# Reordering the prologue of the attention phase (weight split, first projections, weight bounds, second layernorm group) and the tail of the chunk loop

A Trainium2 kernel in raw Bass, reviewed for correctness before it was run.

## The reference

~~~python
import numpy as np
import jax
import jax.numpy as jnp
def _softmax(x, axis=-1):
    return jax.nn.softmax(x, axis=axis)
def _gelu(x):
    return jax.nn.gelu(x, approximate=True)
def _silu(x):
    return jax.nn.silu(x)
def _sigmoid(x):
    return jax.nn.sigmoid(x)
def _layernorm(x, axis=-1, eps=1e-05):
    m = jnp.mean(x, axis=axis, keepdims=True)
    v = jnp.var(x, axis=axis, keepdims=True)
    return (x - m) / jnp.sqrt(v + eps)
def _scatter_add(tgt, idx, src, axis=0):
    return tgt.at[idx].add(src)
def _segment_sum(src, seg, n):
    return jax.ops.segment_sum(src, seg, n)
kernel_name = 'mk_seq_preln_d1_jaxref_r2_d8caa2'
def setup_inputs(seed: int=0):
    np.random.seed(seed)
    _w = jnp.asarray
    def _L0_attn_setup():
        import jax, jax.numpy as jnp
        import numpy as np
        EMBED_DIM = 512
        NUM_HEADS = 16
        HEAD_DIM = EMBED_DIM // NUM_HEADS
        FEATURE_EPS = 1e-06
        DEN_EPS = 1e-06
        key = jax.random.key(seed)
        k_x, k_qw, k_qb, k_ow, k_ob = jax.random.split(key, 5)
        b, l = (2, 1024)
        x = jax.random.normal(k_x, (b, l, EMBED_DIM), dtype=jnp.float32)
        s = 1.0 / np.sqrt(EMBED_DIM)
        qkv_w = jax.random.uniform(k_qw, (3 * EMBED_DIM, EMBED_DIM), minval=-s, maxval=s, dtype=jnp.float32)
        qkv_b = jax.random.uniform(k_qb, (3 * EMBED_DIM,), minval=-s, maxval=s, dtype=jnp.float32)
        out_w = jax.random.uniform(k_ow, (EMBED_DIM, EMBED_DIM), minval=-s, maxval=s, dtype=jnp.float32)
        out_b = jax.random.uniform(k_ob, (EMBED_DIM,), minval=-s, maxval=s, dtype=jnp.float32)
        return {'x': x, 'qkv_w': qkv_w, 'qkv_b': qkv_b, 'out_w': out_w, 'out_b': out_b}
    _L0_attn_in = _L0_attn_setup()
    def _L0_ffn_setup():
        import jax, jax.numpy as jnp
        import numpy as np
        EPS = 1e-05
        key = jax.random.key(seed)
        kx, kw, kb = jax.random.split(key, 3)
        B, S, K, N = (8, 4096, 512, 512)
        x = jax.random.normal(kx, (B, S, K), dtype=jnp.float32)
        W = jax.random.normal(kw, (N, K), dtype=jnp.float32) * 0.02
        weight_scale = jnp.maximum(jnp.max(jnp.abs(W), axis=1, keepdims=True) / 127.0, EPS)
        weight_int8 = jnp.clip(jnp.round(W / weight_scale), -128, 127).astype(jnp.int8)
        bias = jax.random.normal(kb, (N,), dtype=jnp.float32) * 0.01
        return {'x': x, 'weight_int8': weight_int8, 'weight_scale': weight_scale, 'bias': bias}
    _L0_ffn_in = _L0_ffn_setup()
    _d = {'L0_attn_x': _L0_attn_in['x'], 'L0_attn_qkv_w': _L0_attn_in['qkv_w'], 'L0_attn_qkv_b': _L0_attn_in['qkv_b'], 'L0_attn_out_w': _L0_attn_in['out_w'], 'L0_attn_out_b': _L0_attn_in['out_b'], 'L0_ffn_weight_int8': _L0_ffn_in['weight_int8'], 'L0_ffn_weight_scale': _L0_ffn_in['weight_scale'], 'L0_ffn_bias': _L0_ffn_in['bias']}
    _x0 = _d['L0_attn_x']
    _d['L0_attn_x'] = jax.random.normal(jax.random.fold_in(jax.random.key(seed), 1), (8, 1024, 512), dtype=_x0.dtype)
    del _x0
    return _d
def reference(L0_attn_x, L0_attn_qkv_w, L0_attn_qkv_b, L0_attn_out_w, L0_attn_out_b, L0_ffn_weight_int8, L0_ffn_weight_scale, L0_ffn_bias):
    def _L0_attn_ref(x, qkv_w, qkv_b, out_w, out_b):
        import jax, jax.numpy as jnp
        import numpy as np
        EMBED_DIM = 512
        NUM_HEADS = 16
        HEAD_DIM = EMBED_DIM // NUM_HEADS
        FEATURE_EPS = 1e-06
        DEN_EPS = 1e-06
        b, l, e = x.shape
        qkv = (x @ qkv_w.T + qkv_b).reshape(b, l, 3, NUM_HEADS, HEAD_DIM)
        qkv = jnp.transpose(qkv, (2, 0, 3, 1, 4))
        q, k, v = (qkv[0], qkv[1], qkv[2])
        q = jax.nn.relu(q) + FEATURE_EPS
        k = jax.nn.relu(k) + FEATURE_EPS
        kv = jnp.cumsum(jnp.einsum('bhld,bhle->bhlde', k, v), axis=2)
        k_cum = jnp.cumsum(k, axis=2)
        num = jnp.einsum('bhld,bhlde->bhle', q, kv)
        den = jnp.maximum(jnp.einsum('bhld,bhld->bhl', q, k_cum)[..., None], DEN_EPS)
        out = num / den
        out = jnp.transpose(out, (0, 2, 1, 3)).reshape(b, l, e)
        return out @ out_w.T + out_b
    def _L0_ffn_ref(x, weight_int8, weight_scale, bias):
        import jax, jax.numpy as jnp
        import numpy as np
        EPS = 1e-05
        B, S, K = x.shape
        x2 = x.reshape(-1, K)
        x_scale = jnp.maximum(jnp.abs(x2).max() / 127.0, EPS)
        x_int8 = jnp.clip(jnp.round(x2 / x_scale), -128, 127).astype(jnp.int8)
        acc_i32 = jax.lax.dot_general(x_int8, weight_int8.T, dimension_numbers=(((1,), (0,)), ((), ())), preferred_element_type=jnp.int32)
        out = acc_i32.astype(jnp.float32) * x_scale * weight_scale.T
        out = out + bias
        return out.reshape(B, S, -1)
    x = L0_attn_x
    x = x + _L0_attn_ref(_layernorm(x, axis=-1), L0_attn_qkv_w, L0_attn_qkv_b, L0_attn_out_w, L0_attn_out_b)
    x = x + _L0_ffn_ref(_layernorm(x, axis=-1), L0_ffn_weight_int8, L0_ffn_weight_scale, L0_ffn_bias)
    return x
_drawn_inputs = setup_inputs
def setup_inputs(seed=0):
    import zlib
    import numpy as np
    out = dict(_drawn_inputs(seed))
    spreads = {}
    factors = {'L0_attn_qkv_b': 3.677, 'L0_ffn_bias': 6.282}
    for name, (base, spread) in spreads.items():
        noise = np.random.default_rng([zlib.crc32(name.encode()), seed]).standard_normal(out[name].shape)
        drawn = base * np.exp(spread * noise) if base else spread * noise
        out[name] = jnp.asarray(drawn.astype(out[name].dtype))
    for name, factor in factors.items():
        out[name] = (out[name] * factor).astype(out[name].dtype)
    return out
~~~

## The kernel before

This version passed the check below.

Parts that the change does not touch are left out, as marked.

~~~python
from contextlib import ExitStack
import numpy as np
import concourse.bass as bass
from concourse import mybir
ALU = mybir.AluOpType
ACT = mybir.ActivationFunctionType
AX = mybir.AxisListType
F32 = mybir.dt.float32
F32R = mybir.dt.float32r
BF16 = mybir.dt.bfloat16
F16 = mybir.dt.float16
I8 = mybir.dt.int8
I32 = mybir.dt.int32
P = 128
LN_EPS = 1e-05
FEATURE_EPS = 1e-06
DEN_EPS = 1e-06
SCALE_EPS = 1e-05
INT8_MAX = 127.0
SMALLEST = 1e-30
EXPONENT_BITS = 0x7F800000
ROUND_MAGIC = 12582912.0
def build(nc, x, qkv_wt, qkv_b, qk_b, out_wt, out_b, ffn_wt, ffn_scale, ffn_bias, out):
    B, L, E = x.shape
    HEADS = 16
    D = E // HEADS
    EC = E // P
    CHUNK = P
    CB = L // CHUNK
    GROUP = 2
    GT = GROUP * CHUNK
    N = B * CB
    HG = HEADS // 4
    QK = 2 * HG
    VW = D + 1
    HB = HEADS // 2
    AHEAD = 2 * GROUP
    LN_STEPS = 5
    POWER_STEPS = 8
    x_t = x.rearrange("b (c p) e -> (b c) p e", p=P)
    out_t = out.rearrange("b (c p) e -> (b c) p e", p=P)
    x1_spill = nc.dram_tensor("x1_spill", (N, P, E), F32, kind="Internal").ap()
    def tile_of(dram, n):
        return dram[n] if isinstance(n, int) else dram[bass.ds(n, 1)].rearrange("a p e -> (a p) e")
    with ExitStack() as top:
        def sem(name):
            return top.enter_context(nc.semaphore(name))
        def buf(stack, name, shape, dt=F32):
            return stack.enter_context(nc.sbuf_tensor(name, shape, dt))
# ... lines 50 to 57 left out
        consts_loaded = [sem(f"const_loaded{i}") for i in range(7)]
        pool_consts = sem("pool_consts")
        bias_ready = sem("bias_ready")
        w_hi_done = sem("w_hi_done")
        w_lo_done = sem("w_lo_done")
        ffn_w_ready = sem("ffn_w_ready")
        x_loaded = [sem(f"x_loaded{i}") for i in range(CB)]
        x1_stored = [sem(f"x1_stored{i}") for i in range(CB)]
        ln_stats = sem("ln_stats")
        ln_mv = sem("ln_mv")
        ln_var = sem("ln_var")
        ln_sqrt = sem("ln_sqrt")
        ln_step = sem("ln_step")
        xn_ready = sem("xn_ready")
        xb_ready = sem("xb_ready")
        xt_ready = sem("xt_ready")
        xt_hi_done = sem("xt_hi_done")
        xt_lo_done = sem("xt_lo_done")
        qk_ready = sem("qk_ready")
        qk_done = sem("qk_done")
        v_ready = sem("v_ready")
        v_done = sem("v_done")
        sc_ready = sem("sc_ready")
        sc_copied = sem("sc_copied")
        sc_low = sem("sc_low")
        masked = sem("masked")
        v_hi_done = sem("v_hi_done")
        v_lo_done = sem("v_lo_done")
        bias_row_loaded = sem("bias_row_loaded")
        squares_ready = sem("squares_ready")
        sums_ready = sem("sums_ready")
        sums_read = sem("sums_read")
        bounds_ready = sem("bounds_ready")
        power_step = sem("power_step")
        kn_ready = sem("kn_ready")
        kn_copied = sem("kn_copied")
        o_ready = sem("o_ready")
        den_ready = sem("den_ready")
        rden_ready = sem("rden_ready")
        attn_ready = sem("attn_ready")
        st_ready = sem("st_ready")
        s_updated = sem("s_updated")
        at_ready = sem("at_ready")
        at_hi_done = sem("at_hi_done")
        at_lo_done = sem("at_lo_done")
        op_ready = sem("op_ready")
        x1_ready = sem("x1_ready")
        stats2_ready = sem("stats2_ready")
        x1_read = sem("x1_read")
        mv2_ready = sem("mv2_ready")
        batch_stats = sem("batch_stats")
        def upto(b, c, per=1, k=None):
            return (b * CB + c) * per + (per if k is None else k)
        def upto_inner(b, c, per=1, k=None):
            return (b * (CB - 1) + c) * per + (per if k is None else k)
        def batches(eng, body):
            body(0, True, False)
            with eng.Fori(1, B - 1) as b:
                body(b, False, False)
            body(B - 1, False, True)
        with ExitStack() as one:
            w_hi = buf(one, "w_hi", [P, EC, 3 * E], F32R)
            w_lo = buf(one, "w_lo", [P, EC, 3 * E], F32R)
            wo_hi = buf(one, "wo_hi", [P, EC, E], F32R)
            wo_lo = buf(one, "wo_lo", [P, EC, E], F32R)
            stage = buf(one, "stage", [P, 2, 3 * E])
            qk_bias = buf(one, "qk_bias", [P, QK])
            qk_bias_eps = buf(one, "qk_bias_eps", [P, QK])
            v_bias = buf(one, "v_bias", [P, E])
            o_bias = buf(one, "o_bias", [P, E])
# ... lines 128 to 165 left out
            at_lo = buf(one, "at_lo", [P, EC, P], F32R)
            stats2 = buf(one, "stats2", [P, 6])
            recent_stats = buf(one, "recent_stats", [P, CB, 4])
            def bank(name, shape):
                return one.enter_context(nc.psum_tensor(name, shape, F32))
            unit = bank("unit", [P, 2, 512])
            sc = bank("sc", [P, 2, HG, CHUNK])
            o = bank("o", [P, 2, 512])
            st = bank("st", [P, 512])
            misc = bank("misc", [P, 512])
            UNITS = [[("xt", 0)] + [("qk", i) for i in range(6)],
                     [("xt", 1), ("qk", 6), ("qk", 7), ("v", 0), ("v", 1)]]
            order = UNITS[0] + UNITS[1]
            unit_bank = {u: n % 2 for n, u in enumerate(order)}
            assert len(order) % 2 == 0
            sum_banks = [o[:, 0, :], o[:, 1, :], st[:, :]]
            block = one.enter_context(nc.Block())
            @block.sync
            def _(sp):
                def load_x(c):
                    sp.dma_start(xs[:, c, :], x_t[c]).then_inc(x_loaded[c], 16)
                load_x(0)
                load_x(1)
                for i in range(EC):
                    if i >= 2:
                        sp.wait_ge(w_lo_done, i - 1)
                    sp.dma_start(stage[:, i % 2, :], qkv_wt[i * P:(i + 1) * P, :]).then_inc(w_loaded[i % 2], 16)
                for c in range(2, CB):
                    load_x(c)
                for h in range(2):
                    sp.wait_ge(w_lo_done, EC - 1 + h)
                    sp.dma_start(stage[:, h, 0:2 * E].rearrange("p (c n) -> p c n", c=2),
                                 out_wt[2 * h * P:2 * (h + 1) * P, :].rearrange("(c p) n -> p c n", p=P)
                                 ).then_inc(w_loaded[h], 16)
                def store_x1(b, c):
                    sp.wait_ge(x1_ready, upto(b, c))
                    sp.dma_start(tile_of(x1_spill, b * CB + c), xs[:, c % CB, :]).then_inc(x1_stored[c % CB], 16)
                def body(b, first, last):
                    for c in range(CB):
                        if first and c == 0:
                            continue
                        store_x1(b, c - 1)
                        if last and c > 0:
                            continue
                        p = (c - 1) % CB
                        sp.wait_ge(x1_stored[p], (b if c == 0 else b + 1) * 16)
                        sp.wait_ge(x1_read, upto(b, c - 1))
                        sp.dma_start(xs[:, p, :], tile_of(x_t, b * CB + (c - 1 + CB))).then_inc(x_loaded[p], 16)
                batches(sp, body)
                store_x1(B - 1, CB - 1)
                for c in range(CB):
                    sp.wait_ge(x1_stored[c], 16 * B)
            @block.gpsimd
            def _(pool):
                pool.memset(ident[:, :], 0.0).then_inc(pool_consts, 1)
                pool.memset(state[:, :, :, :], 0.0).then_inc(pool_consts, 1)
                pool.memset(v1[:, :, :, :, :], 1.0).then_inc(pool_consts, 1)
                pool.memset(ones_bf[:, :], 1.0).then_inc(pool_consts, 1)
                pool.wait_ge(pool_consts, 4)
                pool.affine_select(out=ident[:, :], in_=ident[:, :], compare_op=ALU.not_equal, fill=1.0,
                                   base=0, pattern=[[-1, P]], channel_multiplier=1).then_inc(pool_consts, 1)
                def add_bias(b, c):
                    pool.wait_ge(xn_ready, upto(b, c))
# ... lines 229 to 232 left out
                def body(b, first, last):
                    for c in range(CB):
                        for r in range(4):
                            pool.wait_ge(sc_low, upto(b, c, 4, r + 1))
                            pool.nop(nofuse=True)
                            for am in (am_hi, am_lo):
                                ins = pool.affine_select(out=am[:, r, :, :], in_=am[:, r, :, :], compare_op=ALU.is_ge,
# ... lines 240 to 246 left out
            def _(pe):
                last_user = [None, None]
                def take_bank(b, kind, c, i):
                    n = unit_bank[(kind, c % GROUP if kind == "xt" else i)]
                    if last_user[n]:
                        was, wc, wi = last_user[n]
                        if was == "xt":
                            pe.wait_ge(xt_lo_done, upto(b, wc))
                        elif was == "qk":
                            pe.wait_ge(qk_done, upto(b, wc, QK // GROUP, wi + 1))
                        else:
                            pe.wait_ge(v_done, upto(b, wc))
# ... lines 259 to 266 left out
                def project_qk(b, g, i):
                    f = ((i + HG) % QK) * P
                    dst = take_bank(b, "qk", GROUP * g, i)
                    if i == 0:
                        pe.wait_ge(xt_lo_done, upto(b, GROUP * g + 1))
                    terms = [(k, wp, xp) for k in range(EC) for wp, xp in ((w_hi, xt_hi), (w_hi, xt_lo), (w_lo, xt_hi))]
                    for n, (k, wp, xp) in enumerate(terms):
                        mm = pe.matmul(dst[:, 0:GT], wp[:, k, f:f + P], xp[:, g % 2, k, :],
                                       start=(n == 0), stop=(n == len(terms) - 1))
                    mm.then_inc(qk_ready, 1)
                def project_v(b, g, j):
                    dst = take_bank(b, "v", GROUP * g + j, j)
                    terms = [(k, wp, xp) for k in range(EC) for wp, xp in ((w_hi, xt_hi), (w_lo, xt_hi), (w_hi, xt_lo))]
                    for n, (k, wp, xp) in enumerate(terms):
                        mm = pe.matmul(dst, xp[:, g % 2, k, j * P:(j + 1) * P], wp[:, k, 2 * E:3 * E],
                                       start=(n == 0), stop=(n == len(terms) - 1))
                    mm.then_inc(v_ready, 1)
                def project(b, g, u):
                    (project_qk if u[0] == "qk" else project_v)(b, g, u[1])
                def place(c):
                    return (c // GROUP) % 2, slice(c % GROUP * P, (c % GROUP + 1) * P)
                def scores(b, c, r, first):
                    par, at = place(c)
                    if r == 0:
                        pe.wait_ge(qk_done, upto(b, c - c % GROUP, QK // GROUP, QK))
                    if not (first and c == 0 and r < 2):
                        pe.wait_ge(sc_low, upto(b, c, 4, r - 1))
                    for g in range(HG):
                        mm = pe.matmul(sc[:, r % 2, g, :], k_t[D * r:D * (r + 1), par, g, at],
                                       q_t[D * r:D * (r + 1), par, g, at], start=True, stop=True)
                    mm.then_inc(sc_ready, 1)
                def transpose_attn(b, c):
# ... lines 299 to 305 left out
                def project_out(b, c):
                    pe.wait_ge(at_lo_done, upto(b, c))
                    terms = [(k, wp, xp) for k in range(EC) for wp, xp in ((wo_hi, at_hi), (wo_lo, at_hi), (wo_hi, at_lo))]
                    for n, (k, wp, xp) in enumerate(terms):
                        mm = pe.matmul(misc[:, :], xp[:, k, :], wp[:, k, :], start=(n == 0), stop=(n == len(terms) - 1))
                    mm.then_inc(op_ready, 1)
                def transpose_keys(b, c, first):
# ... lines 313 to 318 left out
                def outputs(b, c, half, first):
# ... lines 320 to 322 left out
                    if half == 0:
                        pe.wait_ge(v_lo_done, upto(b, c))
                        pe.wait_ge(masked, upto(b, c, 4))
                    clear = True
                    if c > 0:
                        pe.wait_ge(s_updated, upto_inner(b, c - 1, 2, half + 1))
                        for i in range(2):
                            g = 2 * half + i
                            pe.matmul(o[:, half, i * 4 * VW:(i + 1) * 4 * VW], q_t[:, par, g, at],
                                      state[:, g, :, :].rearrange("p h w -> p (h w)"),
                                      start=clear, stop=False, skip_group_check=True)
                            clear = False
                    for n in range(HB):
                        h = half * HB + n
                        for am, vp in ((am_hi, v_hi), (am_hi, v_lo), (am_lo, v_hi)):
                            mm = pe.matmul(o[:, half, n * VW:(n + 1) * VW], am[:, h % 4, h // 4, :],
                                           vp[:, par, c % GROUP, h, :], start=clear,
                                           stop=(n == HB - 1 and am is am_lo), skip_group_check=True)
                            clear = False
                    mm.then_inc(o_ready, 1)
                def keys_values(b, c, half, first):
# ... lines 344 to 348 left out
                    for i in range(2):
                        g = 2 * half + i
                        mm = pe.matmul(st[:, i * 4 * VW:(i + 1) * 4 * VW], kn[:, g, :],
                                       v1[:, par, c % GROUP, 4 * g:4 * g + 4, :].rearrange("p h w -> p (h w)"),
                                       start=True, stop=True)
                    mm.then_inc(st_ready, 1)
                pe.wait_ge(pool_consts, 5)
                for c in range(GROUP):
                    transpose_x(0, c)
                for i in range(EC + 1):
                    pe.wait_ge(squares_ready, i + 1)
                    rows = P if i < EC else 1
                    for n, dst in enumerate(sum_banks):
                        mm = pe.matmul(dst, ones_bf[0:rows, :], squares[0:rows, i % 2, n * E:(n + 1) * E],
                                       start=(i == 0), stop=(i == EC), skip_group_check=True)
                    mm.then_inc(sums_ready, 1)
                pe.wait_ge(w_lo_done, EC)
                for j in range(GROUP):
                    for u in UNITS[j][1:]:
                        project(0, 0, u)
                for c in range(GROUP, AHEAD):
                    transpose_x(0, c)
                def body(b, first, last):
                    if not first:
                        last_user[:] = [("v", j, j) for j in range(2)]
                    for c in range(CB):
                        g = c // GROUP + 1
                        todo = [] if last and g >= CB // GROUP else UNITS[c % GROUP][1:]
                        def projections(n):
                            for u in todo[:n]:
                                project(b, g, u)
                            del todo[:n]
                        todo = list(todo)
                        if not (last and c >= CB - AHEAD):
                            transpose_x(b, c + AHEAD)
                        scores(b, c, 0, first)
                        scores(b, c, 1, first)
                        if not (first and c == 0):
                            transpose_attn(b, c - 1)
                        projections(2)
                        scores(b, c, 2, first)
                        scores(b, c, 3, first)
                        if not (first and c == 0):
                            project_out(b, c - 1)
                        projections(1)
                        if c < CB - 1:
                            transpose_keys(b, c, first)
                        outputs(b, c, 0, first)
                        if c % GROUP == 0:
                            projections(1)
                        outputs(b, c, 1, first)
                        if c < CB - 1:
                            keys_values(b, c, 0, first)
                        projections(1)
                        if c < CB - 1:
                            keys_values(b, c, 1, first)
                        projections(len(todo))
                batches(pe, body)
                transpose_attn(B - 1, CB - 1)
                project_out(B - 1, CB - 1)
            @block.scalar
            def _(act):
                consts = [(qk_bias[:, :], qk_b),
                          (v_bias[:, :], qkv_b[2 * E:3 * E].partition_broadcast(P)),
                          (o_bias[:, :], out_b.partition_broadcast(P)),
                          (bias_row[0:1, :], qkv_b.rearrange("(a n) -> a n", a=1)),
                          (dq_row[:, :], ffn_scale.rearrange("n a -> (n a)").partition_broadcast(P)),
                          (fb_row[:, :], ffn_bias.partition_broadcast(P)),
                          (ffn_i8[:, :, :], ffn_wt.rearrange("(c p) n -> p c n", p=P))]
                for s, (dst, src) in zip(consts_loaded, consts):
                    act.dma_start(dst, src).then_inc(s, 16)
                def ln_root(b, g):
                    act.wait_ge(ln_var, b * (CB // GROUP) + g + 1)
                    act.activation(sq[:, :], ve[:, :], ACT.Sqrt).then_inc(ln_sqrt, 1)
                def split_x(b, c):
                    act.wait_ge(xt_ready, upto(b, c))
                    act.activation(xt_hi[:, (c // GROUP) % 2, :, c % GROUP * P:(c % GROUP + 1) * P],
                                   unit[:, unit_bank[("xt", c % GROUP)], :].rearrange("p (c n) -> p c n", c=EC),
                                   ACT.Copy).then_inc(xt_hi_done, 1)
                def split_values(b, c):
                    act.wait_ge(v_done, upto(b, c))
                    act.activation(v_hi[:, (c // GROUP) % 2, c % GROUP, :, :], v1[:, (c // GROUP) % 2, c % GROUP, :, :],
                                   ACT.Copy).then_inc(v_hi_done, 1)
                def copy_scores(b, c, r, first):
                    if r == 0 and not (first and c == 0):
                        act.wait_ge(o_ready, upto(b, c - 1, 2))
                    act.wait_ge(sc_ready, upto(b, c, 4, r + 1))
                    act.activation(am_hi[:, r, :, :], sc[:, r % 2, :, :], ACT.Copy, scale=a_scale[:, 0:1]).then_inc(sc_copied, 1)
                def split_attn(b, c):
                    act.wait_ge(at_ready, upto(b, c))
                    act.activation(at_hi[:, :, :], misc[:, :].rearrange("p (c n) -> p c n", c=EC),
                                   ACT.Copy).then_inc(at_hi_done, 1)
                ln_root(0, 0)
                for c in range(GROUP):
                    split_x(0, c)
                for i in range(EC):
                    act.wait_ge(w_loaded[i % 2], 16 * (i // 2 + 1))
                    if i >= 2:
                        act.wait_ge(sums_ready, i - 1)
                    act.activation(squares[:, i % 2, :], stage[:, i % 2, :], ACT.Square).then_inc(squares_ready, 1)
                    act.activation(w_hi[:, i, :], stage[:, i % 2, :], ACT.Copy).then_inc(w_hi_done, 1)
                act.wait_ge(consts_loaded[3], 16)
                act.wait_ge(sums_ready, EC - 1)
                act.activation(squares[0:1, EC % 2, :], bias_row[0:1, :], ACT.Square).then_inc(squares_ready, 1)
                act.wait_ge(sums_read, 3)
                act.activation(bounds[:, 0:3], sums[:, 0:3], ACT.Sqrt, scale=2.0 * E * 1.01).then_inc(bounds_ready, 1)
                ln_root(0, 1)
                for h in range(2):
                    act.wait_ge(w_loaded[h], 16 * (EC // 2 + 1))
                    act.activation(wo_hi[:, 2 * h:2 * h + 2, :], stage[:, h, 0:2 * E].rearrange("p (c n) -> p c n", c=2),
                                   ACT.Copy).then_inc(w_hi_done, 1)
                ln_root(0, 2)
                for c in range(GROUP, AHEAD):
                    split_x(0, c)
                act.wait_ge(consts_loaded[6], 16)
                act.activation(ffn_w[:, :, :], ffn_i8[:, :, :].bitcast(I8), ACT.Copy).then_inc(ffn_w_ready, 1)
                act.wait_ge(pool_consts, 5)
                act.activation(ident_bf[:, :], ident[:, :], ACT.Copy).then_inc(ffn_w_ready, 1)
                def body(b, first, last):
                    for c in range(CB):
                        if not (last and c >= CB - AHEAD):
                            split_x(b, c + AHEAD)
                        if first and c == 0:
                            act.wait_ge(power_step, POWER_STEPS)
                        copy_scores(b, c, 0, first)
                        copy_scores(b, c, 1, first)
                        if c % GROUP == 0:
# ... lines 476 to 481 left out
                        if c < CB - 1:
                            act.wait_ge(kn_ready, upto_inner(b, c))
                            act.activation(kn[:, :, :], misc[:, :].rearrange("p (g n) -> p g n", g=HG),
                                           ACT.Copy, scale=a_scale[:, 0:1]).then_inc(kn_copied, 1)
                        if c % GROUP == 1 and not (last and c // GROUP + 3 >= CB // GROUP):
                            ln_root(b, c // GROUP + 3)
# ... lines 488 to 490 left out
            def _(dve):
                def ln_moments(b, g, first):
                    for j in range(GROUP):
                        c = GROUP * g + j
                        dve.wait_ge(x_loaded[c % CB], (b + c // CB + 1) * 16)
                        dve.bn_stats(stats[:, j, :], xs[:, c % CB, :]).then_inc(ln_stats, 1)
                    for j in range(GROUP):
                        dve.wait_ge(ln_stats, upto(b, GROUP * g + j))
                        dve.nop(nofuse=True)
                        dve.bn_aggr(mv[:, j, :], stats[:, j, :]).then_inc(ln_mv, 1)
                    dve.wait_ge(ln_mv, upto(b, GROUP * g + 1))
                    dve.tensor_scalar(ve[:, :], mv[:, :, 1], LN_EPS, None, ALU.add).then_inc(ln_var, 1)
                def ln_normalise(b, g):
                    n = b * (CB // GROUP) + g
                    dve.wait_ge(ln_sqrt, n + 1)
# ... lines 506 to 521 left out
                def split_x(b, c):
                    par, at = (c // GROUP) % 2, slice(c % GROUP * P, (c % GROUP + 1) * P)
                    dve.wait_ge(xt_hi_done, upto(b, c))
                    dve.tensor_tensor(xt_lo[:, par, :, at], unit[:, unit_bank[("xt", c % GROUP)], :].rearrange("p (c n) -> p c n", c=EC),
                                      xt_hi[:, par, :, at].bitcast(F32), ALU.subtract).then_inc(xt_lo_done, 1)
                def finish_projection(b, g, u):
                    kind, i = u
                    if kind == "qk":
                        f = (i + HG) % QK
                        dve.wait_ge(qk_ready, upto(b, GROUP * g, QK // GROUP, i + 1))
                        dve.tensor_scalar((k_t if i < HG else q_t)[:, g % 2, i % HG, :], unit[:, unit_bank[u], 0:GT],
                                          qk_bias_eps[:, f:f + 1], FEATURE_EPS, ALU.add, ALU.max).then_inc(qk_done, 1)
# ... lines 534 to 576 left out
                    dve.wait_ge(rden_ready, upto(b, c, 2, half + 1))
                    dve.tensor_tensor(attn[:, half * HB:(half + 1) * HB, :],
                                      o[:, half, 0:HB * VW].rearrange("p (h w) -> p h w", w=VW)[:, :, 0:D],
                                      rden[:, half, :].unsqueeze(2).to_broadcast([P, HB, D]), ALU.mult).then_inc(attn_ready, 1)
                def add_to_state(b, c, half):
                    dve.wait_ge(st_ready, upto_inner(b, c, 2, half + 1))
                    if c > 0:
                        dve.wait_ge(s_updated, upto_inner(b, c - 1, 2, half + 1))
                    for r in range(4):
                        own = state[D * r:D * (r + 1), 2 * half:2 * half + 2, r, :]
                        new = st[D * r:D * (r + 1), 0:8 * VW].rearrange("p (g h w) -> p g h w", g=2, h=4)[:, :, r, :]
                        if c == 0:
                            ins = dve.tensor_copy(own, new)
                        else:
                            ins = dve.tensor_tensor(own, new, own, ALU.add)
                    ins.then_inc(s_updated, 1)
                ln_moments(0, 0, True)
                ln_normalise(0, 0)
                dve.wait_ge(consts_loaded[0], 16)
                dve.tensor_scalar(qk_bias_eps[:, :], qk_bias[:, :], FEATURE_EPS, None, ALU.add).then_inc(bias_ready, 1)
                for c in range(GROUP):
                    split_x(0, c)
                for i in range(EC):
                    dve.wait_ge(w_hi_done, i + 1)
                    dve.tensor_tensor(w_lo[:, i, :], stage[:, i % 2, :], w_hi[:, i, :].bitcast(F32), ALU.subtract
                                      ).then_inc(w_lo_done, 1)
                dve.wait_ge(sums_ready, EC + 1)
                for n, src in enumerate(sum_banks):
                    dve.tensor_reduce(sums[:, n:n + 1], src, AX.X, ALU.max).then_inc(sums_read, 1)
                n = [0]
                def step(ins):
                    n[0] += 1
                    ins.then_inc(power_step, 1)
                    dve.wait_ge(power_step, n[0])
                dve.wait_ge(bounds_ready, 1)
                step(dve.tensor_scalar(largest[:, 0:1], bounds[:, 0:1], bounds[:, 1:2], SMALLEST, ALU.mult, ALU.max))
                step(dve.tensor_scalar(largest[:, 1:2], bounds[:, 2:3], SMALLEST, None, ALU.max))
                step(dve.tensor_scalar(powers[:, :].bitcast(I32), largest[:, :].bitcast(I32), EXPONENT_BITS, None, ALU.bitwise_and))
                step(dve.reciprocal(inverse[:, :], powers[:, :]))
                step(dve.tensor_scalar(a_scale[:, :], inverse[:, 0:1], 2.0 ** 13 / D, None, ALU.mult))
                step(dve.tensor_scalar(v_scale[:, :], inverse[:, 1:2], 2.0 ** 14, None, ALU.mult))
                step(dve.tensor_scalar(den_eps[:, :], a_scale[:, :], DEN_EPS, None, ALU.mult))
                dve.wait_ge(consts_loaded[1], 16)
                step(dve.tensor_scalar(v_bias_scaled[:, :], v_bias[:, :], v_scale[:, 0:1], None, ALU.mult))
                assert n[0] == POWER_STEPS
                ln_moments(0, 1, True)
                ln_normalise(0, 1)
                for h in range(2):
                    dve.wait_ge(w_hi_done, EC + h + 1)
                    dve.tensor_tensor(wo_lo[:, 2 * h:2 * h + 2, :], stage[:, h, 0:2 * E].rearrange("p (c n) -> p c n", c=2),
                                      wo_hi[:, 2 * h:2 * h + 2, :].bitcast(F32), ALU.subtract).then_inc(w_lo_done, 1)
                dve.wait_ge(bias_ready, 1)
                dve.wait_ge(pool_consts, 5)
                for j in range(GROUP):
                    for u in UNITS[j][1:]:
                        finish_projection(0, 0, u)
                ln_moments(0, 2, True)
                for c in range(GROUP, AHEAD):
                    split_x(0, c)
                ln_normalise(0, 2)
                def body(b, first, last):
                    for c in range(CB):
                        g = c // GROUP + 1
                        todo = [] if last and g >= CB // GROUP else list(UNITS[c % GROUP][1:])
                        def projections(n):
                            for u in todo[:n]:
                                finish_projection(b, g, u)
                            del todo[:n]
                        next_ln = c % GROUP == 1 and not (last and g + 2 >= CB // GROUP)
                        if not (last and c >= CB - AHEAD):
                            split_x(b, c + AHEAD)
                        split_scores(b, c, 0)
                        split_scores(b, c, 1)
                        if not (first and c == 0):
                            split_attn(b, c - 1)
                        if c % GROUP == 0:
                            for j in range(GROUP):
                                split_values(b, c + j)
                        projections(2)
                        split_scores(b, c, 2)
                        split_scores(b, c, 3)
                        if next_ln:
                            ln_moments(b, g + 2, first)
                        if not (first and c == 0):
                            residual(b, c - 1)
                        projections(1)
                        if next_ln:
                            ln_normalise(b, g + 2)
                        if not (first and c == 0):
                            x1_moments(b, c - 1)
                            if c == 0:
                                keep_stats(b - 1)
                        den_max(b, c, 0)
                        den_reciprocal(b, c, 0)
                        if c % GROUP == 0:
                            projections(1)
                        normalise(b, c, 0, first)
                        den_max(b, c, 1)
                        den_reciprocal(b, c, 1)
                        normalise(b, c, 1, first)
                        if c < CB - 1:
                            add_to_state(b, c, 0)
                        projections(1)
                        if c < CB - 1:
                            add_to_state(b, c, 1)
                        projections(len(todo))
                batches(dve, body)
                split_attn(B - 1, CB - 1)
                residual(B - 1, CB - 1)
                x1_moments(B - 1, CB - 1)
                keep_stats(B - 1)
        with ExitStack() as two:
            RING = CB
            ve_all = buf(two, "ve_all", [P, N])
            sq_all = buf(two, "sq_all", [P, N])
            r0_all = buf(two, "r0_all", [P, N])
            t0_all = buf(two, "t0_all", [P, N])
            t1_all = buf(two, "t1_all", [P, N])
            t2_all = buf(two, "t2_all", [P, N])
            rstd_all = buf(two, "rstd_all", [P, N])
            above = buf(two, "above", [P, N])
            below = buf(two, "below", [P, N])
            far = buf(two, "far", [P, N])
            absmax = buf(two, "absmax", [P, N])
            row_max = buf(two, "row_max", [P, 1])
            all_max = buf(two, "all_max", [P, 1])
            x_scale = buf(two, "x_scale", [P, 1])
            inv_scale = buf(two, "inv_scale", [P, 1])
            affine = buf(two, "affine", [P, B, 2, CB])
            cur = buf(two, "cur", [P, 2, CB])
            dq = buf(two, "dq", [P, E])
            x1 = buf(two, "x1", [P, RING, E])
# ... lines 709 to 714 left out
            tp = [two.enter_context(nc.psum_tensor(f"tp{i}", [P, 2 * EC, P], BF16)) for i in range(2)]
            acc = [two.enter_context(nc.psum_tensor(f"acc{i}", [P, E], F32)) for i in range(4)]
# ... lines 717 to 734 left out
            def rounds(eng, body):
                body(0, True, False)
                with eng.Fori(1, B - 1) as i:
                    body(i, False, False)
                body(B - 1, False, True)
            LEAD = RING - 2
            @block2.sync
            def _(sp):
                for t in range(LEAD):
                    sp.dma_start(x1[:, t, :], x1_spill[t]).then_inc(x1_loaded[t], 16)
                def body(i, first, last):
                    for t in range(RING):
                        if not (last and t + LEAD >= RING):
                            p = (t + LEAD) % RING
                            if not (first and t + LEAD < RING):
                                sp.wait_ge(x1b_ready, upto(i, t + LEAD - RING))
                                sp.wait_ge(u_ready, upto(i, t + LEAD - RING))
                            sp.dma_start(x1[:, p, :], tile_of(x1_spill, i * RING + (t + LEAD))).then_inc(x1_loaded[p], 16)
                rounds(sp, body)
            @block2.gpsimd
            def _(pool):
# ... lines 756 to 789 left out
            def _(act):
# ... lines 791 to 793 left out
                def fetch(i, first):
                    if not first:
                        act.wait_ge(u_ready, upto(i, -1))
                    src = affine[:, i] if isinstance(i, int) else affine[:, bass.ds(i, 1)].rearrange("p a s c -> p (a s) c")
                    act.activation(cur[:, :, :], src, ACT.Copy).then_inc(cur_ready, 1)
                    act.wait_ge(cur_ready, i + 1)
                def scale_tile(i, t, first):
# ... lines 801 to 805 left out
                def copy_transposed(i, t, first):
                    act.wait_ge(tp_ready, upto(i, t))
                    if not (first and t < 2):
                        act.wait_ge(acc_ready, upto(i, t - 2))
                    act.activation(xq_t[:, t % 2, :, :], tp[t % 2][:, 0:EC, :], ACT.Copy).then_inc(xq_t_ready, 1)
                def store(i, t):
                    act.wait_ge(res_ready, upto(i, t))
                    act.dma_start(tile_of(out_t, i * RING + t), res[:, t % RING, :]).then_inc(res_stored[t % RING], 16)
                HELD = 5
# ... lines 815 to 830 left out
            def _(dve):
# ... lines 832 to 889 left out
                BACK = 2
# ... lines 891 to 902 left out
def kernel(L0_attn_x, L0_attn_qkv_w, L0_attn_qkv_b, L0_attn_out_w, L0_attn_out_b, L0_ffn_weight_int8,
# ... lines 904 to 907 left out
    E = L0_attn_x.shape[-1]
# ... lines 909 to 920 left out
    ins = [nc.dram_tensor(name, a.shape, mybir.dt.from_np(a.dtype), kind="ExternalInput").ap() for name, a in arrays.items()]
    out = nc.dram_tensor("out", arrays["x"].shape, F32, kind="ExternalOutput").ap()
# ... lines 923 to 926 left out
~~~

## The change

The change shortens the start-up of the attention phase. ScalarE produces the high half of each weight block before its squares, so VectorE can start on the low half sooner. VectorE then finishes the first query and key projections, with the second layernorm group woven between them, before the weight bounds are computed. Only the value projections, which need the scale, wait for the power-of-two steps. In the chunk loop all remaining projections are issued before the second state update, on TensorE and VectorE alike.

~~~diff
--- before.py
+++ after.py
@@ -82,9 +82,8 @@
         sc_low = sem("sc_low")
         masked = sem("masked")
         v_hi_done = sem("v_hi_done")
         v_lo_done = sem("v_lo_done")
-        bias_row_loaded = sem("bias_row_loaded")
         squares_ready = sem("squares_ready")
         sums_ready = sem("sums_ready")
         sums_read = sem("sums_read")
         bounds_ready = sem("bounds_ready")
@@ -188,13 +187,15 @@
                 load_x(1)
                 for i in range(EC):
                     if i >= 2:
                         sp.wait_ge(w_lo_done, i - 1)
+                        sp.wait_ge(squares_ready, i - 1)
                     sp.dma_start(stage[:, i % 2, :], qkv_wt[i * P:(i + 1) * P, :]).then_inc(w_loaded[i % 2], 16)
                 for c in range(2, CB):
                     load_x(c)
                 for h in range(2):
                     sp.wait_ge(w_lo_done, EC - 1 + h)
+                    sp.wait_ge(squares_ready, EC - 1 + h)
                     sp.dma_start(stage[:, h, 0:2 * E].rearrange("p (c n) -> p c n", c=2),
                                  out_wt[2 * h * P:2 * (h + 1) * P, :].rearrange("(c p) n -> p c n", p=P)
                                  ).then_inc(w_loaded[h], 16)
                 def store_x1(b, c):
@@ -398,12 +399,11 @@
                             projections(1)
                         outputs(b, c, 1, first)
                         if c < CB - 1:
                             keys_values(b, c, 0, first)
-                        projections(1)
+                        projections(len(todo))
                         if c < CB - 1:
                             keys_values(b, c, 1, first)
-                        projections(len(todo))
                 batches(pe, body)
                 transpose_attn(B - 1, CB - 1)
                 project_out(B - 1, CB - 1)
             @block.scalar
@@ -444,10 +444,10 @@
                 for i in range(EC):
                     act.wait_ge(w_loaded[i % 2], 16 * (i // 2 + 1))
                     if i >= 2:
                         act.wait_ge(sums_ready, i - 1)
+                    act.activation(w_hi[:, i, :], stage[:, i % 2, :], ACT.Copy).then_inc(w_hi_done, 1)
                     act.activation(squares[:, i % 2, :], stage[:, i % 2, :], ACT.Square).then_inc(squares_ready, 1)
-                    act.activation(w_hi[:, i, :], stage[:, i % 2, :], ACT.Copy).then_inc(w_hi_done, 1)
                 act.wait_ge(consts_loaded[3], 16)
                 act.wait_ge(sums_ready, EC - 1)
                 act.activation(squares[0:1, EC % 2, :], bias_row[0:1, :], ACT.Square).then_inc(squares_ready, 1)
                 act.wait_ge(sums_read, 3)
@@ -599,8 +599,18 @@
                 for i in range(EC):
                     dve.wait_ge(w_hi_done, i + 1)
                     dve.tensor_tensor(w_lo[:, i, :], stage[:, i % 2, :], w_hi[:, i, :].bitcast(F32), ALU.subtract
                                       ).then_inc(w_lo_done, 1)
+                dve.wait_ge(bias_ready, 1)
+                dve.wait_ge(pool_consts, 5)
+                for i in range(2):
+                    finish_projection(0, 0, ("qk", i))
+                ln_moments(0, 1, True)
+                for i in range(2, 4):
+                    finish_projection(0, 0, ("qk", i))
+                ln_normalise(0, 1)
+                for i in range(4, QK):
+                    finish_projection(0, 0, ("qk", i))
                 dve.wait_ge(sums_ready, EC + 1)
                 for n, src in enumerate(sum_banks):
                     dve.tensor_reduce(sums[:, n:n + 1], src, AX.X, ALU.max).then_inc(sums_read, 1)
                 n = [0]
@@ -618,19 +628,14 @@
                 step(dve.tensor_scalar(den_eps[:, :], a_scale[:, :], DEN_EPS, None, ALU.mult))
                 dve.wait_ge(consts_loaded[1], 16)
                 step(dve.tensor_scalar(v_bias_scaled[:, :], v_bias[:, :], v_scale[:, 0:1], None, ALU.mult))
                 assert n[0] == POWER_STEPS
-                ln_moments(0, 1, True)
-                ln_normalise(0, 1)
+                for j in range(GROUP):
+                    finish_projection(0, 0, ("v", j))
                 for h in range(2):
                     dve.wait_ge(w_hi_done, EC + h + 1)
                     dve.tensor_tensor(wo_lo[:, 2 * h:2 * h + 2, :], stage[:, h, 0:2 * E].rearrange("p (c n) -> p c n", c=2),
                                       wo_hi[:, 2 * h:2 * h + 2, :].bitcast(F32), ALU.subtract).then_inc(w_lo_done, 1)
-                dve.wait_ge(bias_ready, 1)
-                dve.wait_ge(pool_consts, 5)
-                for j in range(GROUP):
-                    for u in UNITS[j][1:]:
-                        finish_projection(0, 0, u)
                 ln_moments(0, 2, True)
                 for c in range(GROUP, AHEAD):
                     split_x(0, c)
                 ln_normalise(0, 2)
@@ -675,12 +680,11 @@
                         den_reciprocal(b, c, 1)
                         normalise(b, c, 1, first)
                         if c < CB - 1:
                             add_to_state(b, c, 0)
-                        projections(1)
+                        projections(len(todo))
                         if c < CB - 1:
                             add_to_state(b, c, 1)
-                        projections(len(todo))
                 batches(dve, body)
                 split_attn(B - 1, CB - 1)
                 residual(B - 1, CB - 1)
                 x1_moments(B - 1, CB - 1)
~~~

## The check

The check is the build for the chip, then a run in the instruction-level simulator with its race detector on. The run must end, and the outputs must be finite and agree with the reference within bounds. The ways it can end:

A. it passes
B. a data race: two accesses to the same memory (SBUF, PSUM or DRAM) that nothing orders, a PSUM bank conflict among them
C. a semaphore race: a wait that different increments can meet, or an increment or clear that is not ordered with a wait and can change what the wait sees
D. deadlock or hang: instructions wait on each other for ever, whether the build finds the cycle, the simulator stops, or the run times out
E. NaN or inf turns up in an output or on the way
F. wrong values: finite, but they differ from the reference by more than the check allows
G. a read of memory that was never written or still holds another tile's data, or an access out of bounds
H. the build refuses the kernel: no space, an operand or instruction that the hardware rules do not allow, or a check of the builder such as low-precision accumulation
I. the chip stops the program with an error

## The review, before the run

**Staging buffer.** `stage[:, i % 2, :]` is written by SP's DMA and read by ScalarE (`w_hi`, `squares`) and VectorE (`w_lo`). `w_lo_done` used to cover the Square read, because Square came before the `w_hi` copy on ScalarE. With the order swapped it no longer does, and the change adds `sp.wait_ge(squares_ready, i - 1)`. For i=2 that is 1 (block 0 squared), and for i=3 it is 2. The output weights wait for 3 and 4, which cover blocks 2 and 3. Safe.

**squares.** Reuse of `squares[:, i % 2, :]` still follows `act.wait_ge(sums_ready, i - 1)`. PE reads it after `squares_ready`. Safe.

**Projection order.** PE issues qk 0 to 7, then v 0 and 1. VectorE finishes them in the same order, so the `qk_done` counts match `take_bank`. The v units come after the power steps, so the scale exists by then. The sums live in `o` and `st` and the projections in `unit`, so delaying the `tensor_reduce` overwrites nothing. `qk_bias_eps` is guarded by `bias_ready`. Safe.

**Loop tail.** For even c the six units go 2, 1, 1, 2; for odd c the four go 2, 1, 1. Both engines moved in the same way, between half 0 and half 1 of the state update. No new cycle appears there.

**Removed semaphore.** `bias_row_loaded` has no visible use; the row is guarded by `consts_loaded[3]`.

**Prologue order between VectorE and ScalarE.** This deserves the least trust. VectorE's new order after the `w_lo` loop is:
1. finish qk 0 and 1;
2. `ln_moments(0, 1, True)`;
3. finish qk 2 and 3;
4. `ln_normalise(0, 1)`;
5. finish qk 4 to 7;
6. `dve.wait_ge(sums_ready, EC + 1)` and the three reductions that increment `sums_read`.

`ln_normalise(0, 1)` computes n = 0·4 + 1 = 1 and executes `dve.wait_ge(ln_sqrt, n + 1)`, that is `ln_sqrt >= 2`. Only `ln_root` increments `ln_sqrt`. `ln_root(0, 0)` gives 1 and `ln_root(0, 1)` gives 2.

ScalarE's order here did not change. After the weight loop and the bias-row Square it runs `act.wait_ge(sums_read, 3)`, then the `bounds` activation, and only then `ln_root(0, 1)`. All three `sums_read` increments are in step 6 on VectorE, behind step 4.

So VectorE waits for `ln_sqrt` = 2 with the value at 1, and ScalarE waits for `sums_read` = 3 with the value at 0. Each engine runs its own stream in order, so neither wait can be passed. `ln_var` reaches 2 from step 2, but ScalarE never gets to read it. In the old order the reductions and power steps preceded `ln_moments(0, 1)` and `ln_normalise(0, 1)`, so `sums_read` arrived first.

The other engines stall behind these two:
- PE issues qk 4 and 5, then blocks at qk 6, whose bank 0 was last used by qk 5 and needs its `qk_done`.
- GpSimd waits for an `xn_ready` from group 1.
- SP waits for `x1_ready`.

Nothing else can raise either semaphore. Moving `ln_root(0, 1)` ahead of `act.wait_ge(sums_read, 3)` would break the cycle.

**Could something fail earlier?** The accesses before the stall (stage, squares, `w_hi`, `w_lo`, unit banks, `stats`, `ve`) are all ordered as above. `ve` is rewritten only after `ln_normalise(0, 0)` has seen `ln_sqrt` at 1. No shape, dtype or allocation changed. Numerics are never reached.

Chances: A 2%, B 2%, C 1%, D 93%, E 0%, F 1%, G 0%, H 1%, I 0%.

Forecast: D

## The result

The version deadlocked.

~~~text
DeadlockException: Deadlock detected!
simulate(): machine quiescent with 57 timeline(s) still parked — deadlock:
  core 0 I-303: parked on SemWait { wait: SyncWait { sync_type: semaphore, id: 135, ant_name: Some("xn_ready"), wait_mode: sem_ge_imm, wait_value: Some(3), wait_reg: None }, receive_overhead_ns: 35 }
  core 0 I-305: parked on DeviceAcquire { device: Engine { engine: Pool, component: WAIT_STAGE }, role: OTHER, parts: DeviceParts { mask: 65535, mode: 0 } }
  core 0 I-307: parked on DeviceAcquire { device: Engine { engine: Pool, component: WAIT_STAGE }, role: OTHER, parts: DeviceParts { mask: 65535, mode: 0 } }
  core 0 I-5462: parked on SemWait { wait: SyncWait { sync_type: semaphore, id: 152, ant_name: Some("sums_read"), wait_mode: sem_ge_imm, wait_value: Some(3), wait_reg: None }, receive_overhead_ns: 8 }
  core 0 I-5464: parked on DeviceAcquire { device: Engine { engine: Activation, component: WAIT_STAGE }, role: OTHER, parts: DeviceParts { mask: 65535, mode: 0 } }
  core 0 I-5466: parked on DeviceAcquire { device: Engine { engine: Activation, component: WAIT_STAGE }, role: OTHER, parts: DeviceParts { mask: 65535, mode: 0 } }
  core 0 I-5468: parked on DeviceAcquire { device: Engine { engine: Activation, component: WAIT_STAGE }, role: OTHER, parts: DeviceParts { mask: 65535, mode: 0 } }
  core 0 I-5470: parked on DeviceAcquire { device: Engine { engine: Activation, component: WAIT_STAGE }, role: OTHER, parts: DeviceParts { mask: 65535, mode: 0 } }
  core 0 I-5472: parked on DeviceAcquire { device: Engine { engine: Activation, component: WAIT_STAGE }, role: OTHER, parts: DeviceParts { mask: 65535, mode: 0 } }
  core 0 I-5474: parked on DeviceAcquire { device: Engine { engine: Activation, component: WAIT_STAGE }, role: OTHER, parts: DeviceParts { mask: 65535, mode: 0 } }
  core 0 I-5476: parked on DeviceAcquire { device: Engine { engine: Activation, component: WAIT_STAGE }, role: OTHER, parts: DeviceParts { mask: 65535, mode: 0 } }
  core 0 I-5478: parked on DeviceAcquire { device: Engine { engine: Activation, component: WAIT_STAGE }, role: OTHER, parts: DeviceParts { mask: 65535, mode: 0 } }
  core 0 I-6128: parked on SemWait { wait: SyncWait { sync_type: semaphore, id: 133, ant_name: Some("ln_sqrt"), wait_mode: sem_ge_imm, wait_value: Some(2), wait_reg: None }, receive_overhead_ns: 7 }
  core 0 I-6130: parked on DeviceAcquire { device: Engine { engine: DVE, component: WAIT_STAGE }, role: OTHER, parts: DeviceParts { mask: 65535, mode: 0 } }
[cut]
~~~

## The repair

A later version passed the same check. Against the failing version:

~~~diff
--- before.py
+++ after.py
@@ -444,21 +444,21 @@
                 for i in range(EC):
                     act.wait_ge(w_loaded[i % 2], 16 * (i // 2 + 1))
                     if i >= 2:
                         act.wait_ge(sums_ready, i - 1)
                     act.activation(w_hi[:, i, :], stage[:, i % 2, :], ACT.Copy).then_inc(w_hi_done, 1)
                     act.activation(squares[:, i % 2, :], stage[:, i % 2, :], ACT.Square).then_inc(squares_ready, 1)
                 act.wait_ge(consts_loaded[3], 16)
                 act.wait_ge(sums_ready, EC - 1)
                 act.activation(squares[0:1, EC % 2, :], bias_row[0:1, :], ACT.Square).then_inc(squares_ready, 1)
+                ln_root(0, 1)
                 act.wait_ge(sums_read, 3)
                 act.activation(bounds[:, 0:3], sums[:, 0:3], ACT.Sqrt, scale=2.0 * E * 1.01).then_inc(bounds_ready, 1)
-                ln_root(0, 1)
                 for h in range(2):
                     act.wait_ge(w_loaded[h], 16 * (EC // 2 + 1))
                     act.activation(wo_hi[:, 2 * h:2 * h + 2, :], stage[:, h, 0:2 * E].rearrange("p (c n) -> p c n", c=2),
                                    ACT.Copy).then_inc(w_hi_done, 1)
                 ln_root(0, 2)
                 for c in range(GROUP, AHEAD):
                     split_x(0, c)
                 act.wait_ge(consts_loaded[6], 16)
                 act.activation(ffn_w[:, :, :], ffn_i8[:, :, :].bitcast(I8), ACT.Copy).then_inc(ffn_w_ready, 1)
~~~

## Why

The fault is a cycle between VectorE and ScalarE in the prologue. The change moved `ln_normalise(0, 1)` on VectorE ahead of the three reductions, but left `ln_root(0, 1)` on ScalarE behind the wait for those reductions.

VectorE's code order after the change is:

1. finish qk 0 and 1, then `ln_moments(0, 1, True)`, whose last instruction raises `ln_var` to 2;
2. finish qk 2 and 3;
3. `ln_normalise(0, 1)`, which has n = 0·4 + 1 = 1 and runs `dve.wait_ge(ln_sqrt, n + 1)`, a wait for 2;
4. finish qk 4 to 7;
5. `dve.wait_ge(sums_ready, EC + 1)` and the three `tensor_reduce` instructions, each with `.then_inc(sums_read, 1)`.

ScalarE's code order is the bias-row Square, then `act.wait_ge(sums_read, 3)`, then the `bounds` activation, then `ln_root(0, 1)`. Only `ln_root` raises `ln_sqrt` in the printed code. The call for group 0 has run by then, so the value is 1.

At step 3 VectorE therefore waits for a Sqrt that stands after ScalarE's wait. ScalarE waits for increments that stand at VectorE's step 5, after VectorE's wait. Neither stream can go past its own wait. The tool prints both halves: I-5462 is parked on `sums_read` with `wait_value: Some(3)`, and I-6128 on `ln_sqrt` with `wait_value: Some(2)`.

The third printed semaphore wait, I-303 on `xn_ready` for 3, is a consequence. `add_bias` waits for `upto(b, c)`, and `upto(0, 2)` is 3, so GpSimd waits for chunk 2, the first chunk of layernorm group 1. That group is what VectorE cannot normalise. The `DeviceAcquire` lines name the wait stage of the Pool, Activation and DVE engines, each of which has a semaphore wait parked.

In the passing version VectorE ran the reductions and the power steps before `ln_moments(0, 1, True)` and `ln_normalise(0, 1)`. ScalarE then got `sums_read` = 3 without needing group 1.

The repair moves one line: `ln_root(0, 1)` now stands before `act.wait_ge(sums_read, 3)`. The chain then runs forward:

- ScalarE's bias-row Square lets PE finish the sums and start the projections.
- VectorE finishes qk 0 and 1 and raises `ln_var` to 2.
- ScalarE's `ln_root(0, 1)` raises `ln_sqrt` to 2.
- VectorE normalises group 1, finishes qk 4 to 7 and runs the reductions.
- `sums_read` reaches 3 and ScalarE computes `bounds`.

This cures the cycle. No wait is dropped or weakened, and the repaired version passes the whole check, values included.

The new place is also not arbitrary. PE waits for `squares_ready` up to EC + 1 = 5 before its first projection, and the bias-row Square gives the fifth. By the code, putting `ln_root(0, 1)` before that Square would close another cycle (not run).

The repair leaves the rest of the change as it was: the `squares_ready` waits on SP, the swap of Square and `w_hi`, the removed semaphore and the merged `projections(len(todo))`. None of them lies on the cycle above, and the repaired version passes with them.

The message is cut, so the parked waits of PE and SP are not shown. The increments of `xn_ready` lie in lines left out; that they come from `ln_normalise` is an inference that fits I-303.

## On a chip

It would hang on a chip too: both waits sit in in-order engine streams and nothing else in the printed code raises either semaphore to the value needed. This rests on the code and on the Trainium skill's "Debugging Trainium Hangs", which lists an unsatisfiable set of semaphore waits as a cause of kernel hangs; no chip run is shown.

## The review in hindsight

The review was right on both the letter and the cause. The deciding step was to write VectorE's new prologue as a numbered list and set ScalarE's unchanged order beside it: "All three `sums_read` increments are in step 6 on VectorE, behind step 4." It then put values on both waits, `ln_sqrt` at 1 against 2 and `sums_read` at 0 against 3, and these are two of the three semaphore waits that the tool prints.

Its forecast that GpSimd would stall for an `xn_ready` of group 1 is confirmed by the wait for 3. Its remedy, moving `ln_root(0, 1)` ahead of the wait, is the repair that passed.

Its statements about where PE and SP stop follow from the bank table and the printed code, but the cut message neither confirms nor refutes them. The parts it called safe (staging buffer, `squares`, loop tail, removed semaphore) were kept by the repaired version, which passed.

## What to carry to other kernels

When work is moved earlier on one engine, list every semaphore that the moved code waits on and find the instruction that raises each one on the other engine. Then check what that engine waits for before it gets there: if that is raised by work the move has just passed, the two streams form a cycle. When a helper is split over two engines, such as moments, root and normalise, check the place of its parts on both of them. Do the same count for the repair, because the moved half also has an earliest safe place.
